# A change to a kernel

A Trainium2 kernel in raw Bass. Each change is traced through the code before it is run; then its result is given, and at the end why.

## The inputs

From the reference program:

~~~python
kernel_name = 'mk_sandwich_d1_jaxref_r8_afa092'
_drawn_inputs = setup_inputs
def setup_inputs(seed: int=0):
    np.random.seed(seed)
    _w = jnp.asarray
    def _L0_attn_setup():
        import jax, jax.numpy as jnp
        import numpy as np
        B, S, E, H = (4, 512, 128, 16)
        D = E // H
        def _phi(x):
            return jax.nn.elu(x) + 1.0
        key = jax.random.key(seed)
        k1, k2, k3 = jax.random.split(key, 3)
        x = jax.random.normal(k1, (B, S, E), dtype=jnp.float32)
        W_qkv = jax.random.normal(k2, (E, 3 * E), dtype=jnp.float32) * E ** (-0.5)
        b_qkv = jnp.zeros((3 * E,), dtype=jnp.float32)
        W_proj = jax.random.normal(k3, (E, E), dtype=jnp.float32) * E ** (-0.5)
        b_proj = jnp.zeros((E,), dtype=jnp.float32)
        return {'x': x, 'W_qkv': W_qkv, 'b_qkv': b_qkv, 'W_proj': W_proj, 'b_proj': b_proj}
    _L0_attn_in = _L0_attn_setup()
    def _L0_ffn_setup():
        import jax, jax.numpy as jnp
        import numpy as np
        EPS = 1e-05
        LN_EPS = 1e-05
        NUM_EXPERTS = 8
        TOP_K = 2
        HIDDEN = 128
        INTER = 256
        def _swiglu(x, wg, wu, wd):
            return jax.nn.silu(x @ wg) * (x @ wu) @ wd
        key = jax.random.key(seed)
        ks = jax.random.split(key, 10)
        B, S, H, I, E = (8, 512, HIDDEN, INTER, NUM_EXPERTS)
        std_h = 1.0 / np.sqrt(H)
        std_i = 1.0 / np.sqrt(I)
        return {'x': jax.random.normal(ks[0], (B, S, H), dtype=jnp.float32), 'ln_scale': jnp.ones((H,), dtype=jnp.float32), 'ln_bias': jnp.zeros((H,), dtype=jnp.float32), 'gate_w': jax.random.normal(ks[1], (E, H), dtype=jnp.float32) * 0.01, 'Wg': jax.random.normal(ks[2], (E, H, I), dtype=jnp.float32) * std_h, 'Wu': jax.random.normal(ks[3], (E, H, I), dtype=jnp.float32) * std_h, 'Wd': jax.random.normal(ks[4], (E, I, H), dtype=jnp.float32) * std_i, 'sWg': jax.random.normal(ks[5], (H, I), dtype=jnp.float32) * std_h, 'sWu': jax.random.normal(ks[6], (H, I), dtype=jnp.float32) * std_h, 'sWd': jax.random.normal(ks[7], (I, H), dtype=jnp.float32) * std_i}
    _L0_ffn_in = _L0_ffn_setup()
    _d = {'L0_attn_x': _L0_attn_in['x'], 'L0_attn_W_qkv': _L0_attn_in['W_qkv'], 'L0_attn_b_qkv': _L0_attn_in['b_qkv'], 'L0_attn_W_proj': _L0_attn_in['W_proj'], 'L0_attn_b_proj': _L0_attn_in['b_proj'], 'L0_ffn_ln_scale': _L0_ffn_in['ln_scale'], 'L0_ffn_ln_bias': _L0_ffn_in['ln_bias'], 'L0_ffn_gate_w': _L0_ffn_in['gate_w'], 'L0_ffn_Wg': _L0_ffn_in['Wg'], 'L0_ffn_Wu': _L0_ffn_in['Wu'], 'L0_ffn_Wd': _L0_ffn_in['Wd'], 'L0_ffn_sWg': _L0_ffn_in['sWg'], 'L0_ffn_sWu': _L0_ffn_in['sWu'], 'L0_ffn_sWd': _L0_ffn_in['sWd']}
    _x0 = _d['L0_attn_x']
    _d['L0_attn_x'] = jax.random.normal(jax.random.fold_in(jax.random.key(seed), 1), (8, 1024, 128), dtype=_x0.dtype)
    del _x0
    return _d
def setup_inputs(seed=0):
    import zlib
    import numpy as np
    out = dict(_drawn_inputs(seed))
    spreads = {'L0_attn_b_qkv': (0.0, 0.1),
     'L0_attn_b_proj': (0.0, 0.1),
     'L0_ffn_ln_scale': (1.0, 0.2),
     'L0_ffn_ln_bias': (0.0, 0.1)}
    factors = {}
    for name, (base, spread) in spreads.items():
        noise = np.random.default_rng([zlib.crc32(name.encode()), seed]).standard_normal(out[name].shape)
        drawn = base * np.exp(spread * noise) if base else spread * noise
        out[name] = jnp.asarray(drawn.astype(out[name].dtype))
    for name, factor in factors.items():
        out[name] = (out[name] * factor).astype(out[name].dtype)
    return out
~~~

## The kernel

This version passes the check below. Parts that the changes do not touch are left out, as marked.

~~~python
import concourse.bass as bass
from concourse import mybir
from contextlib import ExitStack
import itertools
import math
P = 128
E = 128
B, S = 8, 1024
NT = S // P
HEADS, D = 16, 8
INTER = 256
IC = INTER // P
NE = 8
TOK = B * S
W = 2 * P
CAP = TOK + W
ROW = E + 16
UNITS = 2 * TOK // W + NE
SLOTS = NE * CAP + NE * W
PADS = 2 * (NE * W + NE * W)
TILES = 2
WSLOTS = 4
XDEEP = 4
ROW_AT = 3
SLOTS_C = 4
LANES = 4
C_ADD_AT = (9, 14)
C_HELD_ADD_AT = (5, 11)
C_SCALE_ADD_AT = (3, 8)
C_GROUPS = ((0, 1, 8), (1, 2, 8), (3, 2, 8), (5, 2, 6), (7, 1, 4))
C_HELD = 3
QU = 8
GROUPS = UNITS // QU
HALF = QU // 2
HALVES = UNITS // HALF
YB = 4
STORED_FIRST = 2
FIRST = 5
N1 = 32
LAST = 2 * TOK // W + NE - 1
N2 = UNITS - N1
J1 = N1 // QU
SEG = 3 * NE
FIRST_DONE = 48
SECOND_DONE = 64
LN_EPS = 1e-5
EPS = 1e-5
SHIFT = 17
WARM = 24
PHI_NEXT_AT = (20, 23)
PHI_1_AT = (5, 9, 13, 16, 20)
THIRD = 0.375
U_REST = 4
X_STATS_AT = (18, 19, 21, 23, 32, 33, 34, 35)
PHI_AT = (13, 16, 20, 22, 24, 26, 31)
WEIGHTS_AT = (3, 4, 5, 6, 7)
ROUTER_AT = tuple(range(47, 63))
PRODUCTS_AT = (44, 51, 62, 70)
SLOTS_AT = (63, 64, 65, 66)
RANK_AT = 4
FIRST_XNORM = 4
STAGES = 7
LATE = 2
STRAND = 6
SPLIT_STEP = 45
SEVENTH = B - 2
RANKS_OF = {5: SEVENTH, 21: B - 1}
T_AT = (14, 16)
LOGITS_AT = 18
COUNT_AT = 24
X_AHEAD = 3
SLOTS7_FROM = 5
MAIN_FROM = 5
ROUTER_FROM = 18
WEIGHTS_FROM = 21
SLOTS_FROM = 22
TABLE_FROM = 24
U_AFTER = 12
UT_AFTER = (14, 16)
EXP_AFTER = {4: SEVENTH, 20: B - 1}
SCATTER_AFTER = (4, 20)
MID = 8
PADS_AFTER = 26
TABLE2_BY = 27
ROWS_AT = 28
LATE_PRODUCTS_AT = (3, 6, 8, 11)
LATE_NORMS = 3
TABLE1_AT = tuple(range(1, 36, 2))
C_LOAD_AT = (51, 53, 55, 57, 59)
C_FROM = 53
C_STRAND = 3
C_NORM_FROM = {0: 62, 1: 67}
C_NORM_STEP = 2
PACK_AT = 5
XNT_AT = 6
Q_AT = 6
XN_TILES = {1: range(0, 4), 2: range(4, 6), 4: range(6, 8)}
EXP_AT = 5
KEEP = 2 * NT * E + NT
def program(nc, x, w_qkv, b_qkv, w_proj, b_proj, ln_scale, ln_bias, gate_w, wg, wu, wd, swg, swu, swd, out):
    f32, f32r, bf16, i32 = mybir.dt.float32, mybir.dt.float32r, mybir.dt.bfloat16, mybir.dt.int32
    ALU, ACT, AX = mybir.AluOpType, mybir.ActivationFunctionType, mybir.AxisListType
# ... lines 103 to 105 left out
    wgu_dram = nc.dram_tensor("wgu_dram", (NE, P, 2 * INTER), f32, kind="Internal").ap()
    slots_dram = nc.dram_tensor("slots_dram", (SLOTS, ROW), f32, kind="Internal").ap()
    routed_dram = nc.dram_tensor("routed_dram", (2 * TOK + PADS, E), f32, kind="Internal").ap()
    routed_v = routed_dram[0:2 * TOK, :].rearrange("(b p t) f -> b p (t f)", b=B, p=P)
    ctx = ExitStack()
    with ctx:
        def sb(name, shape, dt=f32):
            return ctx.enter_context(nc.sbuf_tensor(name, shape, dt))
        def pb(name):
            return ctx.enter_context(nc.psum_tensor(name, [P, 512], f32))
        def sem(name):
            return ctx.enter_context(nc.semaphore(name))
# ... lines 118 to 121 left out
        swdn = sb("swdn", [P, IC * E])
        ident = sb("ident", [P, P])
        ones = sb("ones", [P, P])
        ones_bf = sb("ones_bf", [P, 512], bf16)
# ... lines 126 to 145 left out
        unit_no = sb("unit_no", [P, UNITS])
        pad_rows = sb("pad_rows", [P, TILES * NE, ROW])
        keep = sb("keep", [P, B, KEEP])
        gu_stage = keep[:, B - 2:B, 0:NE // 2 * 2 * INTER]
# ... lines 150 to 198 left out
        xb = [xn, v1]
        yb = [pk, pqT[:, :].rearrange("p (t n) -> p t n", n=E),
              wgu[0][:, WSLOTS:WSLOTS + 2, :].rearrange("p e n -> p (e n)").rearrange("p (t n) -> p t n", n=E), att]
        xbT = sb("xbT", [P, XDEEP, W])
        yi = sb("yi", [P, 2 * YB, NT], i32)
        other = sb("other", [P, 2 * YB, NT])
        yw = sb("yw", [P, 2 * YB, NT])
        cnt = sb("cnt", [P, NE])
        cnt2 = sb("cnt2", [P, NE])
# ... lines 208 to 214 left out
        through = sb("through", [P, 1 + NE])
# ... lines 216 to 242 left out
        r_c = sb("r_c", [P, 2, 2 * NT])
        bank_t = [pb("bank_t0"), pb("bank_t1")]
        bank_p = [pb("bank_p0"), pb("bank_p1")]
        bank_g = [pb("bank_g0"), pb("bank_g1")]
# ... lines 247 to 260 left out
        gate_ps, up_ps, y_ps, xbT_ps = sem("gate_ps"), sem("up_ps"), sem("y_ps"), sem("xbT_ps")
        cnt_ps = sem("cnt_ps")
        sgate_ps, sup_ps, sy_ps = sem("sgate_ps"), sem("sup_ps"), sem("sy_ps")
        xnT_sb, q_exp, kv_exp, uT_sb, r_done = sem("xnT_sb"), sem("q_exp"), sem("kv_exp"), sem("uT_sb"), sem("r_done")
        xbT_sb = sem("xbT_sb")
        ssilu, sy_sb = sem("ssilu"), sem("sy_sb")
        silu, y_sb = sem("silu"), sem("y_sb")
# ... lines 268 to 280 left out
        res_ready = sem("res_ready")
        lane_out = [sem("lane_out0"), sem("lane_out1"), sem("lane_out2"), sem("lane_out3")]
        pads_in = sem("pads_in")
        xb_in = [sem(f"xb_in{i}") for i in range(QU)]
        y_out = [[sem(f"y_out{i}_{t}") for t in range(TILES)] for i in range(YB)]
        stored = sem("stored")
        minus_set = sem("minus_set")
# ... lines 288 to 291 left out
        def of(b, n, k=0):
            return b * n + k
        def is_int(b):
            return isinstance(b, int)
        def w_unit(i):
            return wgu[0][:, i % WSLOTS, :]
        def pair(b):
            places = [wgu[1][:, i * NE // 2:(i + 1) * NE // 2, :].rearrange("p e n -> p (e n)") for i in range(2)]
            places += [pad_rows[:, :, :].rearrange("p e n -> p (e n)")[:, 0:2 * NT * E], u_rows_[:, :, :, :].rearrange("p a t n -> p (a t n)")[:, 0:2 * NT * E]]
            return places[b % SLOTS_C].rearrange("p (t c n) -> p t c n", c=2, n=E)
        def late(b):
            return is_int(b) and b >= B - LATE
        def uT_at(b):
            return xnT if is_int(b) and b == B - 1 else uT
        def kept(b, a, z):
            return keep[:, ds(b, 1), a:z].rearrange("p b n -> p (b n)")
        def schedule(step):
            for s in range(B):
                step(s, s % 2)
        def u_bank(k, i):
            return bank_t[1 if is_int(k) and k == B - 1 else 1 - i]
        def kv_bank(f, i):
            return ring[(2 * (f % 2) + 2 + i) % 4] if i < 3 else bank_p[0]
        def attn_bank(s, i):
            return bank_p[i] if i < 2 else ring[(2 * (s % 2) + 2 + i) % 4]
        def x_bank(n):
            return bank_t[0 if n < N1 else n % 2]
        def y_bank(n):
            return bank_h[n % 2]
        def has(b):
            return not is_int(b) or 0 <= b < B
        block = ctx.enter_context(nc.Block())
        @block.sync
        def _(sp):
            def load_x(b):
                if b >= 2:
                    sp.wait_ge(x_loaded[b % 2], 16 * (b // 2))
                sp.dma_start(kept(b, 0, NT * E), x_v[b, :, :]).then_inc(x_loaded[b % 2], 16)
            load_x(0)
            sp.dma_start(wqkv[:, :], w_qkv).then_inc(w_loaded, 16)
            for i in range(3):
                sp.dma_start(bias3[i:i + 1, :], b_qkv.rearrange("(a n) -> a n", a=1)).then_inc(w_loaded, 16)
            sp.dma_start(gate_t[:, :], gate_w.rearrange("e f -> f e"), allow_slow_non_contiguous=True).then_inc(w_loaded, 16)
            sp.dma_start(ln_sc[:, :], ln_scale.rearrange("(f a) -> f a", a=1)).then_inc(w_loaded, 16)
            sp.dma_start(ln_bi[:, :], ln_bias.rearrange("(f a) -> f a", a=1)).then_inc(w_loaded, 16)
            load_x(1)
            sp.dma_start(swgu[:, 0:INTER], swg).then_inc(sw_loaded, 16)
            sp.dma_start(swgu[:, INTER:2 * INTER], swu).then_inc(sw_loaded, 16)
            sp.dma_start(swdn[:, :].rearrange("p (c n) -> p c n", c=IC), swd.rearrange("(c p) n -> p c n", p=P)).then_inc(sw_loaded, 16)
            load_x(2)
            load_x(3)
# ... lines 343 to 363 left out
            word = sp.alloc_register("word")
            rows_of_units = slots_dram.rearrange("(n p t) f -> n p t f", p=P, t=TILES)
            def load_word(n):
                sp.reg_load(word, unit_word[0:1, n:n + 1])
                return sp.snap(word, min_val=0, max_val=(SLOTS // W << ROW_AT) - 1)
            def load_weights(n, e):
                sp.dma_start(w_unit(n), wgu_dram[ds(e, 1), :, :].rearrange("e p n -> p (e n)")).then_inc(w_in[n % WSLOTS], 16)
            def load_unit(n, at):
                i = n % QU
                sp.dma_start(xb[i // HALF][:, TILES * (i % HALF):TILES * (i % HALF) + TILES, :],
                             rows_of_units[ds(at, 1), :, :, :].rearrange("n p t f -> (n p) t f")).then_inc(xb_in[i], 16)
            def first_weights(n):
                load_weights(n, sp.value_load(unit_ei[0:1, n:n + 1], min_val=0, max_val=NE - 1))
            def first_rows(n):
                at = sp.value_load(unit_row[0:1, n:n + 1], min_val=0, max_val=(SLOTS // W - 1) << ROW_AT)
                load_unit(n, (at >> ROW_AT).with_bounds(min_val=0, max_val=SLOTS // W - 1))
            def load_pads():
                sp.wait_ge(pads_ready, 1)
                for e in range(NE):
                    row = sp.value_load(pad_i[0:1, e:e + 1], min_val=0, max_val=NE * CAP - W)
                    sp.dma_start(slots_dram[ds(row, W), :].rearrange("(p t) n -> p (t n)", t=TILES),
                                 pad_rows[:, TILES * e:TILES * e + TILES, :].rearrange("p t n -> p (t n)")).then_inc(pads_in, 16)
            def load_pair(b):
                if b >= SLOTS_C:
                    sp.wait_ge(pair_read, b - SLOTS_C + 1)
                sp.dma_start(pair(b).rearrange("p t c n -> p (t c n)"), routed_v[b, :, :]).then_inc(pair_in[b % SLOTS_C], 16)
            def load_last_pair():
                sp.wait_ge(pair_read, B - SLOTS_C)
                for done, at in ((pair_in[(B - 1) % SLOTS_C], slice(0, NT * E)), (pair_in_2, slice(NT * E, 2 * NT * E))):
                    sp.dma_start(pair(B - 1).rearrange("p t c n -> p (t c n)")[:, at], routed_v[B - 1, :, at]).then_inc(done, 16)
            def store(b):
                sp.wait_ge(res_ready, b + 1)
                sp.dma_start(out_v[b, :, :], kept(b, 0, NT * E)).then_inc(stored, 16)
            def store_last():
                mid = NT // 2 * E
                for i, (a, z) in enumerate(((mid, 2 * mid), (0, mid))):
                    sp.wait_ge(res_ready, B + i)
                    sp.dma_start(out_v[B - 1, :, a:z], kept(B - 1, a, z)).then_inc(stored, 16)
            sp.wait_ge(table_ready, 1)
            sp.wait_ge(w_out, 32)
            for n in range(WSLOTS):
                first_weights(n)
            for lane in lane_out:
                sp.wait_ge(lane, 16 * (2 * NT // LANES) * FIRST)
            sp.wait_ge(xnT_ps, 2 * B)
            for n in range(HALF):
                first_rows(n)
            sp.wait_ge(sum_ps, B)
            for n in range(HALF, QU):
                first_rows(n)
            for n in range(LAST - WSLOTS):
                sp.wait_ge(up_ps, n + 1)
                if n + WSLOTS == N1:
                    sp.wait_ge(table_ready, 2)
                number = load_word(n)
                load_weights(n + WSLOTS, (number & (NE - 1)).with_bounds(min_val=0, max_val=NE - 1))
                if n == PADS_AFTER:
                    load_pads()
                if n % HALF == 0:
                    sp.wait_ge(yi_sb, n // HALF + 1)
                if n + QU < N1 or N1 <= n < LAST - QU:
                    load_unit(n + QU, (number >> ROW_AT).with_bounds(min_val=0, max_val=SLOTS // W - 1))
                if n == ROWS_AT:
                    sp.wait_ge(pads_in, 16 * NE)
                    for lane in lane_out:
                        sp.wait_ge(lane, 16 * (2 * NT // LANES) * B)
                if n in (ROWS_AT, ROWS_AT + 1):
                    half = N1 + (n - ROWS_AT) * HALF
                    for i in range(half, half + HALF):
                        first_rows(i)
                if n == C_LOAD_AT[0]:
                    for place in y_out:
                        for done in place:
                            sp.wait_ge(done, 16 * HALF * (FIRST_DONE // HALF // YB))
                if n in C_LOAD_AT:
                    load_pair(C_LOAD_AT.index(n))
            for place in y_out:
                for done in place:
                    sp.wait_ge(done, 16 * HALF * (SECOND_DONE // HALF // YB))
            for b in range(FIRST, B - 1):
                load_pair(b)
            for b in range(STORED_FIRST):
                store(b)
            for place in range(YB):
                for done in y_out[place]:
                    sp.wait_ge(done, 16 * len([n for n in range(LAST) if n // HALF % YB == place]))
            load_last_pair()
            for b in range(STORED_FIRST, B - 1):
# ... lines 452 to 455 left out
        def _(pool):
            g = nc.gpsimd
            n = [0]
            def link(ins):
                n[0] += 1
                ins.then_inc(setup, 1)
            link(g.memset(ident[:, :], 0.0))
            link(g.memset(ones[:, :], 1.0))
            link(g.memset(ones_bf[:, :], 1.0))
# ... lines 465 to 482 left out
            for i in range(QU):
                link(g.memset(powers[:, i:i + 1], float(NE ** i)))
            link(g.memset(unit_e[:, 0:2], 0.0))
            link(g.iota(tok2[:, :].rearrange("p (b t) -> p b t", b=B), [[2 * S, B], [2, NT]], base=0, channel_multiplier=2 * NT, allow_small_or_imprecise_dtypes=True))
            link(g.iota(unit_no[:, :], [[1, UNITS]], base=0, channel_multiplier=0, allow_small_or_imprecise_dtypes=True))
            pool.wait_ge(setup, n[0])
            link(g.affine_select(out=ident[:, :], in_=ident[:, :], compare_op=ALU.not_equal, fill=1.0, base=0, pattern=[[-1, P]], channel_multiplier=1))
            link(g.affine_select(out=tri[:, :], in_=tri[:, :], compare_op=ALU.is_gt, fill=0.0, base=0, pattern=[[1, P]], channel_multiplier=-1))
            link(g.affine_select(out=lower8[:, :, :], in_=lower8[:, :, :], compare_op=ALU.is_ge, fill=0.0, base=0, pattern=[[1, NE], [-1, NE]], channel_multiplier=0))
            link(g.affine_select(out=lower[:, :, :], in_=lower[:, :, :], compare_op=ALU.is_ge, fill=0.0, base=0, pattern=[[1, SEG], [-1, SEG]], channel_multiplier=0))
            link(g.affine_select(out=head_mask[:, :], in_=head_mask[:, :], compare_op=ALU.is_ge, fill=0.0, base=0, pattern=[[-D, HEADS]], channel_multiplier=1))
            pool.wait_ge(setup, n[0])
            g.affine_select(out=head_mask[:, :], in_=head_mask[:, :], compare_op=ALU.is_ge, fill=0.0, base=D - 1, pattern=[[D, HEADS]], channel_multiplier=-1).then_inc(consts, 1)
            pool.wait_ge(zero_rows, 2)
            link(g.iota(spare_rows[:, :, E:E + 1], [[2, TILES * NE], [0, 1]], base=2 * TOK + 2 * NE * W, channel_multiplier=2 * TILES * NE, allow_small_or_imprecise_dtypes=True))
            link(g.iota(pad_rows[:, :, E:E + 1], [[2 * P, TILES * NE], [0, 1]], base=2 * TOK, channel_multiplier=2, allow_small_or_imprecise_dtypes=True))
            pool.wait_ge(setup, n[0])
            pool.sem_inc(spares, 1)
            pool.wait_ge(ew_loaded, 16 * (4 + NE))
            def scatter(k, par):
                pool.wait_ge(slots_ready, k + 1)
                for i in range(2 * NT):
                    t, c = divmod(i, 2)
                    at = k * 2 * NT + i
                    if i % LANES == 0 and at:
                        for lane in lane_out:
                            pool.wait_ge(lane, 16 * (at // LANES))
                    g.indirect_dma_start(slots_dram, bass.IndirectOffsetOnAxis(ap=slot_i[par][:, c * NT + t:c * NT + t + 1], axis=0),
                                         u_row[par][:, t, :], None).then_inc(lane_out[i % LANES], 16)
            def scatter_y(n):
                h, k = n // HALF, n % HALF
                if k == 0:
                    pool.wait_ge(yi_sb, h + 1)
                if 0 < n < N1 and n % 2 == 0:
                    for done in y_out[(n - 1) // HALF % YB]:
                        pool.wait_ge(done, 16 * ((n - 1) // HALF // YB * HALF + (n - 1) % HALF + 1))
                for t in range(TILES):
                    pool.wait_ge(y_sb, TILES * n + t + 1)
                    at = TILES * k + t
                    g.indirect_dma_start(routed_dram, bass.IndirectOffsetOnAxis(ap=yi[:, h % (2 * YB), at:at + 1], axis=0), yb[h % YB][:, at, :], None).then_inc(y_out[h % YB][t], 16)
            for k in range(SEVENTH):
                scatter(k, k % 2)
            for n in range(SCATTER_AFTER[0]):
                scatter_y(n)
            scatter(SEVENTH, SEVENTH % 2)
            for n in range(*SCATTER_AFTER):
                scatter_y(n)
            scatter(B - 1, (B - 1) % 2)
            for n in range(SCATTER_AFTER[1], LAST):
                scatter_y(n)
        @block.tensor
        def _(pe):
            mm = nc.tensor.matmul
            pe.wait_ge(consts, 1)
            def gate_sums():
                pe.wait_ge(setup_ps, 1)
                mm(bank_h[0][:, 0:NE], ones[:, :], gate_s[:, :], start=True, stop=True)
                mm(bank_h[0][:, NE:2 * NE], ln_bi_w[:, :], gate_t[:, :], start=True, stop=True).then_inc(setup_ps, 1)
            def attn(k):
                pe.wait_ge(kvm_sb, k + 1)
# ... lines 543 to 555 left out
            def transpose_xn(f):
                pe.wait_ge(xn_act, of(f, 1, 1))
                for i in range(2):
# ... lines 559 to 570 left out
                    for t in range(4 * i, 4 * i + 4):
                        last = nc.tensor.transpose(bank_t[i][:, (t % 4) * P:(t % 4 + 1) * P], xn[:, t, 0:E], ident[:, :])
                    last.then_inc(xnT_ps, 1)
            def queries(f):
                for i in range(2):
                    pe.wait_ge(xnT_sb, of(f, 2, i + 1))
                    if not is_int(f) or f > 0:
                        pe.wait_ge(att_sb, of(f, 4, i - 1))
                    if f == 0:
                        mm(bank_p[i][:, :], wqkv[:, 0:E], xnT[:, i * 512:(i + 1) * 512], start=True, stop=False)
                        pe.wait_ge(bias_set, 1)
                        mm(bank_p[i][:, :], bias_bf[:, 0:E], ones_bf[:, :], start=False, stop=True).then_inc(q_ps, 1)
                    else:
                        mm(bank_p[i][:, :], bias_bf[:, 0:E], ones_bf[:, :], start=True, stop=False)
                        mm(bank_p[i][:, :], wqkv[:, 0:E], xnT[:, i * 512:(i + 1) * 512], start=False, stop=True).then_inc(q_ps, 1)
            def keys_values(f):
# ... lines 587 to 590 left out
                for i in range(4):
                    if i == 3:
                        pe.wait_ge(pq_sb, 2 * f + 1)
                    for h in range(2):
                        t = 2 * i + h
                        o = kv_bank(f, i)[:, 256 * h:256 * h + 256]
                        mm(o, ones_bf[:, 0:P], bias_bf[:, E:3 * E], start=True, stop=False)
                        last = mm(o, xnT[:, t * P:(t + 1) * P], wqkv[:, E:3 * E], start=False, stop=True)
                    last.then_inc(kv_ps, 1)
            def key_sums(f):
                for t in range(NT):
                    if t % 2 == 0:
                        pe.wait_ge(pk_sb, of(f, 4, t // 2 + 1))
                    last = mm(bank_t[0][:, 0:E + 1], pk[:, t, :], v1[:, t, 0:E + 1], start=t == 0, stop=t == NT - 1)
                last.then_inc(sum_ps, 1)
            def shared(m, par, stage, tiles=range(4)):
                half = 1 if stage in (3, 5, 6) else 0
                H = m * 2 + half
                k = par * 2 + half
                first = is_int(m) and m == 0 and half == 0
                def gate_up(c, which):
                    bank = ring[(k + 2 * c + which) % 4]
                    last = mm(bank[:, :], swgu[:, which * INTER + c * P:which * INTER + (c + 1) * P], uT_at(m)[:, half * 512:(half + 1) * 512], start=True, stop=True)
                    last.then_inc(sup_ps if which else sgate_ps, 1)
                if first and stage == 0:
                    pe.wait_ge(setup_ps, 3)
# ... lines 617 to 634 left out
                if stage in (4, 6):
                    pe.wait_ge(shid_sb, of(m, 4, 2 * half + 2))
                    for t in tiles:
                        for c in range(IC):
                            last = mm(ring[k % 4][:, t * P:(t + 1) * P], hid_s[:, half, c, t * P:(t + 1) * P], swdn[:, c * E:(c + 1) * E], start=c == 0, stop=c == IC - 1)
                    if t == 3:
                        last.then_inc(sy_ps, 1)
            def transpose_u(k, par, uses):
                for i in uses:
                    pe.wait_ge(u_act if i else u_dve, of(k, 1, 1))
                    if i == 1 and has(k + 1):
                        pe.wait_ge(kvm_sb, of(k, 1, 2))
                    if i == 1 and k == B - 1:
                        pe.wait_ge(uT_sb, 2 * k + 1)
                    for t in range(4 * i, 4 * i + 4):
                        last = nc.tensor.transpose(u_bank(k, i)[:, (t % 4) * P:(t % 4 + 1) * P], u_row[par][:, t, 0:E], ident[:, :])
                    last.then_inc(uT_ps, 1)
            def logits(k):
                for t in range(NT):
                    if t % 4 == 0:
                        pe.wait_ge(uT_sb, of(k, 2, t // 4 + 1))
                    last = mm(bank_t[1][:, t * NE:(t + 1) * NE], uT_at(k)[:, t * P:(t + 1) * P], gate_c[:, :], start=True, stop=True)
                last.then_inc(logit_ps, 1)
            def ranks(m):
                pe.wait_ge(oh_ready, of(m, 1, 1))
                o = bank_t[1]
                if m in (FIRST, B - 1):
                    mm(o[:, 128:128 + NE], ones_bf[:, 0:P], total_bf[:, :], start=True, stop=True)
                oh = oh_bf[:, :, :].rearrange("p t e -> p (t e)")
                mm(o[:, 64:128], tri[:, :], oh, start=True, stop=False)
                for s in range(1, NT):
                    mm(o[:, 64 + s * NE:128], ones_bf[:, 0:P], oh[:, 0:(NT - s) * NE], start=False, stop=False)
                mm(o[:, 64:128], ones_bf[:, 0:P], total_bf[:, :].unsqueeze(1).to_broadcast([P, NT, NE]), start=False, stop=True).then_inc(rank_ps, 1)
# ... lines 668 to 691 left out
            def late_stages(m):
                for stage in range(STAGES):
                    shared(m, m % 2, stage)
            def last_batch(n):
                m = B - 1
                if n in T_AT:
                    transpose_u(m, m % 2, [T_AT.index(n)])
                if n == LOGITS_AT:
                    pe.wait_ge(uT_sb, 2 * B)
                    logits(m)
                if n in RANKS_OF:
                    ranks(RANKS_OF[n])
                if n == COUNT_AT:
                    pe.wait_ge(oh_ready, B + 1)
                    mm(bank_t[1][:, 128:128 + NE], ones_bf[:, 0:P], total_bf[:, :], start=True, stop=True).then_inc(cnt_ps, 1)
            for _ in range(WARM):
                mm(bank_h[1][:, 0:P], ident[:, :], ident[:, :], start=True, stop=True)
            transpose_xn(0)
            pe.wait_ge(w_loaded, 16 * 7)
            queries(0)
            gate_sums()
            keys_values(0)
            pe.wait_ge(sw_loaded, 16 * 3)
            schedule(step)
            pe.wait_ge(table_ready, 1)
            pack_reg = pe.alloc_register("pack")
            def load_pack(j):
                pe.reg_load(pack_reg, unit_pack[0:1, ds(j, 1)])
            def group_experts():
                at = {i: 3 * (i if i >= 0 else QU + 2 + i) for i in range(-2, QU)}
                number = pe.snap(pack_reg, min_val=0, max_val=(1 << 3 * (QU + 2)) - 1)
                return {i: ((number >> at[i]) & (NE - 1)).with_bounds(min_val=0, max_val=NE - 1) for i in at}
            def transpose_x(x_bank_, i, j):
                k = i % QU
                pe.wait_ge(xb_in[k], (j + i // QU) * 16 + 16)
                for t in range(TILES):
                    last = nc.tensor.transpose(x_bank_[:, t * P:(t + 1) * P], xb[k // HALF][:, TILES * (k % HALF) + t, 0:E], ident[:, :])
                last.then_inc(xbT_ps, 1)
            def gate_up(j, n_, i, first):
                pe.wait_ge(w_in[i % WSLOTS], j * (16 * QU // WSLOTS) + 16 * (i // WSLOTS) + 16)
                for bank, which, done, read in ((bank_g, 0, gate_ps, silu), (bank_p, 1, up_ps, hid_sb)):
                    if not first or i >= 2:
                        pe.wait_ge(read, n_ - 1)
                    for c in range(IC):
                        last = mm(bank[i % 2][:, c * W:(c + 1) * W], w_unit(i)[:, which * INTER + c * P:which * INTER + (c + 1) * P], xbT[:, i % XDEEP, :], start=True, stop=True)
                    last.then_inc(done, 1)
            def down(n_, i, e, first):
                if not first:
                    pe.wait_ge(y_sb, TILES * n_ - TILES)
                bank = bank_h[i % 2]
                for t in range(TILES):
                    for c in range(IC):
                        last = mm(bank[:, t * E:(t + 1) * E], hid[:, i % XDEEP, c * W + t * P:c * W + (t + 1) * P],
                                  wdn[:, ds(e, 1), c * E:(c + 1) * E].rearrange("p e n -> p (e n)"), start=c == 0, stop=c == IC - 1)
                last.then_inc(y_ps, 1)
            def group(j, one, first, final, downs_from=0):
                e = group_experts()
                units = LAST - (GROUPS - 1) * QU if final and not one else QU
                for i in range(units):
                    n_ = j * QU + i
                    if one:
                        last_batch(n_)
                    if not (final and i >= units - X_AHEAD):
                        pe.wait_ge(xbT_sb, n_ + 3 if one else n_ + 2)
                        transpose_x(bank_t[0 if one else (i + X_AHEAD) % 2], i + X_AHEAD, j)
                    pe.wait_ge(xbT_sb, n_ + 1)
                    gate_up(j, n_, i, first)
                    if i == PACK_AT and not final:
                        load_pack(j + 1)
                    if i >= (2 if first else downs_from):
                        down(n_ - 2, (i - 2) % QU, e[i - 2], first and one and i < 4)
                return e
            def drain(j, e, units=QU):
                for i in (units - 2, units - 1):
                    n_ = j * QU + i
                    pe.wait_ge(hid_sb, n_ + 1)
                    down(n_, i, e[i], False)
            load_pack(0)
            pe.wait_ge(sy_sb, 2 * (B - LATE))
            pe.wait_ge(att_sb, 4 * B)
            pe.wait_ge(uT_sb, 2 * (B - 1))
            for n in range(X_AHEAD):
                if n:
                    pe.wait_ge(xbT_sb, n)
                transpose_x(bank_t[0], n, 0)
            for j in range(J1):
                e = group(j, True, j * QU in (0, MID), j == J1 - 1)
                if (j + 1) * QU == MID:
                    drain(j, e)
                    pe.wait_ge(silu, MID)
                    pe.wait_ge(y_sb, TILES * MID)
                    late_stages(B - 2)
                    pe.wait_ge(sy_sb, 2 * (B - 1))
            pe.wait_ge(hid_sb, N1 - 1)
            down(N1 - 2, QU - 2, e[QU - 2], False)
            pe.wait_ge(table_ready, 2)
            load_pack(J1)
            for n in range(X_AHEAD):
                if n >= 2:
                    pe.wait_ge(xbT_sb, N1 + n - 1)
                transpose_x(bank_t[n % 2], n, J1)
            group(J1, False, False, False, 1)
            with pe.Fori(J1 + 1, GROUPS - 1) as j:
                group(j, False, False, False)
            e = group(GROUPS - 1, False, False, True)
            drain(GROUPS - 1, e, LAST - (GROUPS - 1) * QU)
            pe.wait_ge(silu, LAST)
            pe.wait_ge(y_sb, TILES * LAST)
            late_stages(B - 1)
        @block.scalar
        def _(act):
            A = nc.scalar.activation
            def xnT_of(f):
                for i in range(2):
                    act.wait_ge(xnT_ps, of(f, 2, i + 1))
                    A(xnT[:, i * 512:(i + 1) * 512], bank_t[i][:, :], ACT.Copy).then_inc(xnT_sb, 1)
            def exps_q(f):
                for i in range(2):
                    act.wait_ge(q_ps, of(f, 2, i + 1))
                    A(q_e[:, i, :], bank_p[i][:, :], ACT.Exp, bias=minus1[:, 0:1]).then_inc(q_exp, 1)
            def exps_kv(f):
                for i in range(4):
                    act.wait_ge(kv_ps, of(f, 4, i + 1))
                    o = kv_bank(f, i)[:, :].rearrange("p (h n) -> p h n", h=2)
                    A(v1[:, 2 * i:2 * i + 2, 0:E], o[:, :, E:2 * E], ACT.Copy)
                    A(k_e[:, i, :, :], o[:, :, 0:E], ACT.Exp, bias=minus1[:, 0:1]).then_inc(kv_exp, 1)
            def silu_of(n):
                act.wait_ge(gate_ps, n + 1)
                A(act_g[n % XDEEP], bank_g[n % 2][:, :], ACT.Silu).then_inc(silu, 1)
            def u_of(k, par):
                act.wait_ge(norm_done, of(k, 1, 3))
                for t in range(NT // 2, NT):
                    ins = A(u_row[par][:, t, 0:E], kept(k, t * E, (t + 1) * E), ACT.Identity, bias=nb_r[par][:, t:t + 1], scale=r_r[par][:, NT + t:NT + t + 1])
                ins.then_inc(u_act, 1)
            def xn_of(f, par, tiles):
                act.wait_ge(norm_done, of(f, 1, 1))
                for t in tiles:
                    ins = A(xn[:, t, 0:E], kept(f, t * E, (t + 1) * E), ACT.Identity, bias=nb_r[par][:, NT + t:NT + t + 1], scale=r_r[par][:, 2 * NT + t:2 * NT + t + 1])
                if t == (NT - 1 if f else NT // 2 - 1):
                    ins.then_inc(xn_act, 1)
            def router_exp(m):
                act.wait_ge(r_ready, of(m, 1, 1))
                A(r_exp[:, :, :], r_in[:, :, :], ACT.Exp).then_inc(r_done, 1)
            def uT_of(k, i):
                if i:
                    A(u_row[k % 2][:, :, E], tok2[:, k * NT:(k + 1) * NT], ACT.Copy)
                act.wait_ge(uT_ps, of(k, 2, i + 1))
                A(uT_at(k)[:, i * 512:(i + 1) * 512], u_bank(k, i)[:, :], ACT.Copy).then_inc(uT_sb, 1)
            def step(s, par):
                if has(s):
# ... lines 842 to 861 left out
            def shared(m, par, stage):
                half = 1 if stage in (3, 5, 6) else 0
                k = par * 2 + half
                if stage in (0, 2, 3, 5):
                    c = 1 if stage in (2, 5) else 0
                    act.wait_ge(sgate_ps, of(m, 4, 2 * half + c + 1))
                    if not (is_int(m) and m == 0 and half == 0):
                        act.wait_ge(shid_sb, of(m, 4, 2 * half + c - 1))
                    A(act_s[:, c, :], ring[(k + 2 * c) % 4][:, :], ACT.Silu).then_inc(ssilu, 1)
                if stage in (4, 6):
                    act.wait_ge(sy_ps, of(m, 2, half + 1))
                    A(kept(m, (NT + 4 * half) * E, (NT + 4 * half + 4) * E), ring[k % 4][:, :], ACT.Copy).then_inc(sy_sb, 1)
            def late_stages(m):
                for stage in range(STAGES):
                    shared(m, m % 2, stage)
            def last_batch(n):
                m = B - 1
                if n == U_AFTER:
                    u_of(m, m % 2)
                if n in UT_AFTER:
                    uT_of(m, UT_AFTER.index(n))
                if n in EXP_AFTER:
                    router_exp(EXP_AFTER[n])
            act.wait_ge(minus_set, 1)
            act.wait_ge(consts, 1)
            A(warm[:, :], minus1[:, 0:1], ACT.Exp)
            n_zero = TILES * NE * ROW
            for rows in (spare_rows, pad_rows[:, :, :]):
                A(rows.rearrange("p e n -> p (e n)"), minus1[:, 0:1].to_broadcast([P, n_zero]), ACT.Copy, scale=0.0).then_inc(zero_rows, 1)
            xn_of(0, 0, range(NT // 2))
            xnT_of(0)
            schedule(step)
            def x_of(n):
                act.wait_ge(xbT_ps, n + 1)
                A(xbT[:, n % XDEEP, :], x_bank(n)[:, 0:W], ACT.Copy).then_inc(xbT_sb, 1)
            def y_of(n):
                h, k = n // HALF, n % HALF
                act.wait_ge(y_ps, n + 1)
                if k == 0:
                    if h >= YB:
                        for done in y_out[h % YB]:
                            act.wait_ge(done, 16 * HALF * (h // YB))
                    else:
                        act.wait_ge((sum_ps, attn_ps, setup_ps, x1_done)[h], (B, 4 * B, 3, B)[h])
                for t in range(TILES):
                    at = TILES * k + t
                    A(yb[h % YB][:, at, :], y_bank(n)[:, t * E:(t + 1) * E], ACT.Copy, scale=yw[:, h % (2 * YB), at:at + 1]).then_inc(y_sb, 1)
            def c_norm(g):
                first, batches, act_tiles = C_GROUPS[g]
                act.wait_ge(rc_ready, g + 1)
                for h in range(batches):
                    for t in range(act_tiles):
                        y = kept(first + h, (NT + t) * E, (NT + t + 1) * E)
                        at = slice(h * NT + t, h * NT + t + 1)
                        ins = A(y, y, ACT.Identity, bias=shift[:, g % 2, at], scale=r_c[:, g % 2, at])
                        if t == act_tiles - 1:
                            ins.then_inc(y_normed, 1)
                        yield
            def units():
                for n in range(X_AHEAD):
                    x_of(n)
                for n in range(LAST):
                    if n == MID:
# ... lines 925 to 928 left out
                        act.wait_ge(shid_sb, 4 * (B - 1))
                    if not N1 <= n + X_AHEAD < N1 + X_AHEAD and n + X_AHEAD < LAST:
                        x_of(n + X_AHEAD)
                    silu_of(n)
                    if n >= 2 and n not in (MID, MID + 1, N1):
                        y_of(n - 2)
                    if n == N1 - 1:
                        y_of(n - 1)
                        for k in range(N1, N1 + X_AHEAD):
                            x_of(k)
                    last_batch(n)
# ... lines 940 to 958 left out
        def _(dv):
            v = nc.vector
            base, n = [0], [0]
            def inc(ins):
                n[0] += 1
                ins.then_inc(dve, 1)
                return n[0]
            def wait(k=None):
                dv.wait_ge(dve, base[0] + (n[0] if k is None else k))
            def link(ins):
                inc(ins)
                wait()
# ... lines 971 to 995 left out
            def tile_stats(src, st):
                for t in range(NT):
                    k = inc(v.bn_stats(st(t), src(t)))
                    if t < NT - 1:
                        yield
                return k
            def moments(st, mean2, sums, gap, var, eps, k):
                wait(k)
# ... lines 1004 to 1047 left out
            def phi(f):
# ... lines 1049 to 1060 left out
                v.tensor_tensor(kvm[:, 0:E].rearrange("p (h m) -> p h m", m=D), bank_t[0][:, 0:E].rearrange("p (h m) -> p h m", m=D),
                                head_mask[:, :].unsqueeze(2).to_broadcast([P, HEADS, D]), ALU.mult)
                v.tensor_scalar(kvm[:, E:E + HEADS], head_mask[:, :], bank_t[0][:, E:E + 1], None, ALU.mult).then_inc(kvm_sb, 1)
                yield
            def hidden(n):
                dv.wait_ge(silu, n + 1)
                dv.wait_ge(up_ps, n + 1)
                v.tensor_tensor(hid[:, n % XDEEP, :], act_g[n % XDEEP], bank_p[n % 2][:, :], ALU.mult).then_inc(hid_sb, 1)
            def products(m, par):
                for half in range(2):
                    for c in range(2):
                        count = of(m, 4, 2 * half + c + 1)
                        dv.wait_ge(ssilu, count)
                        dv.wait_ge(sup_ps, count)
                        if not (is_int(m) and m == 0):
                            dv.wait_ge(sy_ps, of(m, 2, half - 1))
                        v.tensor_tensor(hid_s[:, half, c, :], act_s[:, c, :], ring[(par * 2 + half + 2 * c + 1) % 4][:, :], ALU.mult).then_inc(shid_sb, 1)
                        yield
            def attention(f):
                for i in range(4):
# ... lines 1081 to 1085 left out
                    for h in range(2):
                        last = v.tensor_tensor(att[:, 2 * i + h, :].rearrange("p (h m) -> p h m", m=D), a[:, h, 0:E].rearrange("p (h m) -> p h m", m=D),
                                               zr[:, i % 2, h, :].unsqueeze(2).to_broadcast([P, HEADS, D]), ALU.mult)
                    last.then_inc(att_sb, 1)
                    yield
                dv.wait_ge(att_sb, of(f, 4, 4))
            def residual(k, par):
                x1 = kept(k, 0, NT * E).rearrange("p (t n) -> p t n", n=E)
                for t in range(NT):
                    last = v.scalar_tensor_tensor(out=x1[:, t, :], in0=att[:, t, :], scalar=r_a[:, t:t + 1], in1=kept(k, t * E, (t + 1) * E), op0=ALU.mult, op1=ALU.add)
                    if t < NT - 1:
                        yield
                last.then_inc(x1_done, 1)
                v.scalar_tensor_tensor(out=kept(k, 2 * NT * E, KEEP), in0=mean_a[:, :], scalar=-0.5, in1=r_a[:, :], op0=ALU.mult, op1=ALU.mult)
                yield
                dv.wait_ge(x1_done, of(k, 1, 1))
                dv.sem_inc(dve_passed, 1)
                yield from tile_stats(lambda t: x1[:, t, :], lambda t: st_r[par][:, t, :])
            def x_stats(g, par):
                dv.wait_ge(x_loaded[par], (g - par) * 8 + 16)
                dv.sem_inc(dve_passed, 1)
                yield from tile_stats(lambda t: kept(g, t * E, (t + 1) * E), lambda t: st_r[par][:, NT + t, :])
                yield
            def norms(k, g, par):
# ... lines 1110 to 1121 left out
                if k is not None and (not is_int(k) or k >= 2):
                    for lane in lane_out:
                        dv.wait_ge(lane, 16 * (2 * NT // LANES) * (k - 1))
                    dv.sem_inc(dve_passed, 1)
                v.scalar_tensor_tensor(out=nb_r[par][:, a:z], in0=mean_r[:, a:z], scalar=-0.5, in1=r_r[par][:, NT + a:NT + z], op0=ALU.mult, op1=ALU.mult).then_inc(norm_done, 1)
                yield
            def u_rows(k, par):
                dv.wait_ge(norm_done, of(k, 1, 3))
                dv.sem_inc(dve_passed, 1)
                for t in range(NT // 2):
                    last = v.tensor_scalar(u_row[par][:, t, 0:E], kept(k, t * E, (t + 1) * E), r_r[par][:, NT + t:NT + t + 1], nb_r[par][:, t:t + 1], ALU.mult, ALU.add)
                    if t < NT // 2 - 1:
                        yield
                last.then_inc(u_dve, 1)
                yield
                c = inc(v.tensor_tensor(r_4[:, :], ve_r[:, NT:2 * NT], r_r[par][:, NT:2 * NT], ALU.mult))
# ... lines 1138 to 1142 left out
            def att_norm(f):
                k = yield from tile_stats(lambda t: att[:, t, :], lambda t: st_a[:, t, :])
                yield from moments(st_a[:, :, :], mean_a[:, :], sum_a[:, :], gap_a[:, :], ve_a[:, :], E * LN_EPS, k)
                yield from rsqrt(r_a[:, :], ve_a[:, :], nt_a[:, :])
            def bc(a):
                return a.unsqueeze(2).to_broadcast([P, NT, NE])
            def per_e(a):
                return a.unsqueeze(1).to_broadcast([P, NT, NE])
# ... lines 1151 to 1216 left out
            def slots(m, par):
                dv.wait_ge(rank_ps, of(m, 1, 1))
                wait(total_at[0])
                if m == FIRST:
                    v.tensor_copy(cnt[:, :], bank_t[1][:, 128:128 + NE]).then_inc(count1, 1)
                if m == B - 1:
                    inc(v.tensor_copy(cnt2[:, :], bank_t[1][:, 128:128 + NE]))
                v.tensor_tensor(pos[:, :, :], bank_t[1][:, 64:128].rearrange("p (t e) -> p t e", e=NE), per_e(region[:, :]), ALU.add).then_inc(rank_read, 1)
                c = inc(v.tensor_tensor(total[:, :], total[:, :], total_new[:, :], ALU.add))
                yield
# ... lines 1227 to 1238 left out
            def main(s, par):
                if has(s - 1):
                    yield from residual(s - 1, 1 - par)
                    yield from norms(s - 1, s + 1 if has(s + 1) else None, 1 - par)
                    yield from u_rows(s - 1, 1 - par)
                if has(s):
                    yield from attention(s)
                    yield from att_norm(s)
            def x_first(g, par):
                yield from x_stats(g, par)
                yield from norms(None, g, par)
                if g == 1:
                    yield from x_stats(g + 1, 1 - par)
            def nothing():
                return iter(())
# ... lines 1254 to 1371 left out
            def closing(m, tail):
                yield from slots(m, m % 2)
                for _ in tail:
                    yield
                dv.wait_ge(slots_ready, B)
                v.tensor_copy(total_bf[:, :], total[:, :]).then_inc(oh_ready, 1)
                yield
            def second_last(m):
                yield from slots(m, m % 2)
                yield from weights(m, m % 2)
            def some(strand, count):
                for _ in range(count):
                    next(strand)
                    yield
# ... lines 1386 to 1413 left out
            for t in range(NT // 2, NT):
                last = v.tensor_scalar(xn[:, t, 0:E], kept(0, t * E, (t + 1) * E), r_r[0][:, 2 * NT + t:2 * NT + t + 1], nb_r[0][:, NT + t:NT + t + 1], ALU.mult, ALU.add)
            last.then_inc(xn_dve, 1)
            for _ in weights_setup():
                pass
# ... lines 1419 to 1425 left out
            def tails(h):
# ... lines 1427 to 1430 left out
                if h >= 2 * YB:
                    for done in y_out[h % YB]:
                        dv.wait_ge(done, 16 * HALF * (h // YB - 1))
                own = unit_ef[:, h * HALF:(h + 1) * HALF].unsqueeze(2).to_broadcast([P, HALF, TILES])
                c = inc(v.tensor_tensor(other[:, place, :].rearrange("p (u t) -> p u t", t=TILES), x_[:, :, E + 1].rearrange("p (u t) -> p u t", t=TILES), own, ALU.not_equal))
# ... lines 1436 to 1446 left out
            def unit(n):
                if n % HALF == 0:
                    for _ in tails(n // HALF):
                        pass
                hidden(n)
# ... lines 1452 to 1466 left out
            def last_sums():
# ... lines 1468 to 1470 left out
                for h, done, count in ((0, pair_in[b % SLOTS_C], 16 * (b // SLOTS_C + 1)), (1, pair_in_2, 16)):
                    at = slice(h * NT // 2, (h + 1) * NT // 2)
                    dv.wait_ge(done, count)
                    v.tensor_tensor(pair(b)[:, at, 0, :], pair(b)[:, at, 0, :], pair(b)[:, at, 1, :], ALU.add).then_inc(pair_sum, 1)
                    dv.wait_ge(pair_sum, B + h)
# ... lines 1476 to 1493 left out
            def c_norm(g):
                first, batches, act_tiles = C_GROUPS[g]
                dv.wait_ge(rc_ready, g + 1)
                for h in range(batches):
                    for t in range(act_tiles, NT):
                        y = kept(first + h, (NT + t) * E, (NT + t + 1) * E)
                        at = slice(h * NT + t, h * NT + t + 1)
                        inc(v.tensor_scalar(y, y, r_c[:, g % 2, at], shift[:, g % 2, at], ALU.mult, ALU.add))
            def c_add(g, k):
                first, batches, _ = C_GROUPS[g]
                for b in range(first, first + batches):
                    wait(k)
                    dv.wait_ge(y_normed, b + 1)
                    v.tensor_tensor(kept(b, 0, NT * E), kept(b, 0, NT * E), kept(b, NT * E, 2 * NT * E), ALU.add).then_inc(res_ready, 1)
                    yield
# ... lines 1509 to 1561 left out
            dv.wait_ge(sy_ps, 2 * (B - LATE))
            def strand(n_):
                steps = STRAND
                while pieces and n_ >= pieces[0][0] and steps:
                    steps -= 1
                    if next(pieces[0][1], pieces) is pieces:
                        assert n_ < pieces[0][2]
                        pieces.pop(0)
# ... lines 1570 to 1587 left out
_INS = ['L0_attn_x', 'L0_attn_W_qkv', 'L0_attn_b_qkv', 'L0_attn_W_proj', 'L0_attn_b_proj', 'L0_ffn_ln_scale',
        'L0_ffn_ln_bias', 'L0_ffn_gate_w', 'L0_ffn_Wg', 'L0_ffn_Wu', 'L0_ffn_Wd', 'L0_ffn_sWg', 'L0_ffn_sWu', 'L0_ffn_sWd']
def kernel(**inputs):
# ... lines 1591 to 1596 left out
    for name in _INS:
        a = _np.ascontiguousarray(inputs[name])
        arrays[f"in_{name}"] = a
        args.append(nc.dram_tensor(f"in_{name}", a.shape, _mybir.dt.from_np(a.dtype), kind="ExternalInput").ap())
    args.append(nc.dram_tensor("out_dram", (B, S, E), _mybir.dt.float32, kind="ExternalOutput").ap())
# ... lines 1602 to 1605 left out
~~~

## The check

Each version is built for the chip and then run in the instruction-level simulator with its race detector on. The run must end, and the outputs must be finite and agree with the reference within bounds. A version can fail by a data race, a semaphore race, a deadlock, NaN or inf, wrong values, a read of memory that it has not written, or a refusal by the build. The simulator fills memory that was never written with NaN and refuses most reads of bytes that still belong to an earlier tile.

## Change 1, to the kernel above

~~~diff
--- before.py
+++ after.py
@@ -314,8 +314,8 @@
             return ring[(2 * (f % 2) + 2 + i) % 4] if i < 3 else bank_p[0]
         def attn_bank(s, i):
             return bank_p[i] if i < 2 else ring[(2 * (s % 2) + 2 + i) % 4]
-        def x_bank(n):
-            return bank_t[0 if n < N1 else n % 2]
+        def x_place(n):
+            return bank_t[0][:, n % 2 * W:(n % 2 + 1) * W] if n < N1 else bank_t[n % 2][:, 0:W]
         def y_bank(n):
             return bank_h[n % 2]
         def has(b):
@@ -721,11 +721,11 @@
                 at = {i: 3 * (i if i >= 0 else QU + 2 + i) for i in range(-2, QU)}
                 number = pe.snap(pack_reg, min_val=0, max_val=(1 << 3 * (QU + 2)) - 1)
                 return {i: ((number >> at[i]) & (NE - 1)).with_bounds(min_val=0, max_val=NE - 1) for i in at}
-            def transpose_x(x_bank_, i, j):
+            def transpose_x(place, i, j):
                 k = i % QU
                 pe.wait_ge(xb_in[k], (j + i // QU) * 16 + 16)
                 for t in range(TILES):
-                    last = nc.tensor.transpose(x_bank_[:, t * P:(t + 1) * P], xb[k // HALF][:, TILES * (k % HALF) + t, 0:E], ident[:, :])
+                    last = nc.tensor.transpose(place[:, t * P:(t + 1) * P], xb[k // HALF][:, TILES * (k % HALF) + t, 0:E], ident[:, :])
                 last.then_inc(xbT_ps, 1)
             def gate_up(j, n_, i, first):
                 pe.wait_ge(w_in[i % WSLOTS], j * (16 * QU // WSLOTS) + 16 * (i // WSLOTS) + 16)
@@ -752,8 +752,8 @@
                     if one:
                         last_batch(n_)
                     if not (final and i >= units - X_AHEAD):
-                        pe.wait_ge(xbT_sb, n_ + 3 if one else n_ + 2)
-                        transpose_x(bank_t[0 if one else (i + X_AHEAD) % 2], i + X_AHEAD, j)
+                        pe.wait_ge(xbT_sb, n_ + 2)
+                        transpose_x(x_place((i + X_AHEAD) % 2 + (0 if one else N1)), i + X_AHEAD, j)
                     pe.wait_ge(xbT_sb, n_ + 1)
                     gate_up(j, n_, i, first)
                     if i == PACK_AT and not final:
@@ -771,9 +771,9 @@
             pe.wait_ge(att_sb, 4 * B)
             pe.wait_ge(uT_sb, 2 * (B - 1))
             for n in range(X_AHEAD):
-                if n:
-                    pe.wait_ge(xbT_sb, n)
-                transpose_x(bank_t[0], n, 0)
+                if n >= 2:
+                    pe.wait_ge(xbT_sb, n - 1)
+                transpose_x(x_place(n), n, 0)
             for j in range(J1):
                 e = group(j, True, j * QU in (0, MID), j == J1 - 1)
                 if (j + 1) * QU == MID:
@@ -789,7 +789,7 @@
             for n in range(X_AHEAD):
                 if n >= 2:
                     pe.wait_ge(xbT_sb, N1 + n - 1)
-                transpose_x(bank_t[n % 2], n, J1)
+                transpose_x(x_place(N1 + n), n, J1)
             group(J1, False, False, False, 1)
             with pe.Fori(J1 + 1, GROUPS - 1) as j:
                 group(j, False, False, False)
@@ -893,7 +893,7 @@
             schedule(step)
             def x_of(n):
                 act.wait_ge(xbT_ps, n + 1)
-                A(xbT[:, n % XDEEP, :], x_bank(n)[:, 0:W], ACT.Copy).then_inc(xbT_sb, 1)
+                A(xbT[:, n % XDEEP, :], x_place(n), ACT.Copy).then_inc(xbT_sb, 1)
             def y_of(n):
                 h, k = n // HALF, n % HALF
                 act.wait_ge(y_ps, n + 1)
~~~

### Trace

**Step 1. The hunks.**
- Hunk 1: `x_bank(n)` becomes `x_place(n)`. For n < N1 = 32 it returns columns `n % 2 * W` to `(n % 2 + 1) * W` of `bank_t[0]`, with W = 256. For n ≥ 32 it returns `bank_t[n % 2][:, 0:W]`.
- Hunk 2: `transpose_x` takes `place` and writes `place[:, t*P:(t+1)*P]`, t = 0, 1. The `xb_in[k]` wait and the `xbT_ps` increment are unchanged.
- Hunk 3: in `group`, the TensorE wait on `xbT_sb` for `one` goes from `n_ + 3` to `n_ + 2`. The target becomes `x_place((i + X_AHEAD) % 2 + (0 if one else N1))`.
- Hunk 4: the first prologue waits `xbT_sb >= n - 1` for n ≥ 2, where it waited `>= n` for n ≥ 1. The target is `x_place(n)`.
- Hunk 5: the second prologue targets `x_place(N1 + n)`.
- Hunk 6: ScalarE `x_of(n)` reads `x_place(n)` into `xbT[:, n % XDEEP, :]`.

**Step 2. Shapes and legality.**
`pb` allocates `[P, 512]` f32, which is 2048 bytes per partition, one bank. The halves are columns 0:256 (bytes 0 to 1023) and 256:512 (bytes 1024 to 2047), on all 128 partitions.
Each transpose writes 128 fp32 columns at offsets 0, 128, 256 or 384, inside the bank and 4-byte aligned. TensorE writes PSUM and ScalarE reads it, both allowed. The copy moves [128, 256] into a [128, 256] slice of `xbT`.
No tensor is added, so SBUF and PSUM use stays as it was. No reference to `x_bank` remains in the printed lines. Parts of `units` and `step` are left out and are not judged here.

**Step 3. Do writer and reader name the same columns?**
In `group` with `one`, the unit transposed is u = n_ + 3 = 8j + i + 3, and the place is `x_place((i + 3) % 2)`. QU = 8 is even, so (i + 3) % 2 = u % 2.
- j = 0, i = 0: u = 3, written to 256:512, and `x_of(3)` reads 256:512.
- j = 1, i = 5: u = 16, written to 0:256, and `x_of(16)` reads 0:256.
- j = 3 (final): transposes stop after i = 4, u = 31, columns 256:512, matched by `x_of(31)`.

The prologue writes units 0, 1, 2 to halves 0, 1, 0. Every `x_of(u)` follows `act.wait_ge(xbT_ps, n + 1)`, whose increment sits on the last transpose of unit u. The Trainium skill, "PSUM — Partial Sum Buffer", states that matmuls complete in program order, so both 128-column pieces have landed. Columns 256:512 are written by unit 1 before `x_of(1)` reads them, which rules out an unwritten read.

**Step 4. Is a half overwritten before its copy ends?**
`xbT_sb` rises by one at the end of each `x_of`, so value c means units 0 to c−1 are copied. Unit u reuses the half of unit u−2 and needs c ≥ u−1.
- Prologue n = 2: waits `n - 1` = 1, unit 0 copied.
- n_ = 0, u = 3: waits 2, unit 1 copied.
- n_ = 13, u = 16: waits 15, unit 14 copied.
- n_ = 28, u = 31: waits 30, unit 29 copied.

At the level of bytes, `pe.wait_ge(xbT_sb, n_ + 2)` closes the reuse.

**Step 5. Is the bank shared between two engines at one time?**
The two halves are one bank, `bank_t[0]`, across all four quadrants. The same skill page states that two engines on one bank and quadrant collide even at different addresses. It reports a TensorE write against a ScalarE read raising the error at disjoint columns too, and its rule is to guard by bank, not by address.

First prologue, by hand:
- n = 0: TensorE waits `xb_in[0] >= 16`, writes columns 0:256, and `xbT_ps` becomes 1.
- ScalarE `x_of(0)` waits `xbT_ps >= 1` and reads columns 0:256.
- n = 1: `if n >= 2` is false, so no `xbT_sb` wait is made. TensorE waits only `xb_in[1] >= 16`, a DMA semaphore raised by `first_rows(1)`, and writes columns 256:512.

Does anything place that write after `x_of(0)`? The old line `pe.wait_ge(xbT_sb, 1)` did, and it is gone. The SP loads for `xb_in[0..3]` are issued together, with no wait on `xbT_sb`.
Does anything place it before the read? `x_of(0)` needs only `xbT_ps >= 1`, while unit 1 signals value 2. The write of unit 1 and the read of unit 0 are unordered in both directions, in the same bank.

The loop repeats the pattern:
- n = 2 waits 1, while `x_of(1)` may be reading 256:512 as TensorE writes 0:256.
- n_ = 0 waits 2, and unit 3 is written while `x_of(2)` may still run. The following `pe.wait_ge(xbT_sb, n_ + 1)` asks for 1 and comes after the transpose.
- n_ = 13 waits 15, and unit 16 overlaps `x_of(15)`.
- n_ = 28 waits 30, and unit 31 overlaps `x_of(30)`.

The old value `n_ + 3` = u required unit u−1 to be copied, which kept ScalarE out of the bank. That is 31 unordered pairs, for u = 1 to 31.

**Step 6. The second phase, n ≥ 32.**
`x_place(N1 + n)` equals `bank_t[n % 2][:, 0:256]`, since 32 is even. That is the old target, and the waits `N1 + n - 1` and `n_ + 2` are the old ones. Here neighbouring units sit in different banks: unit 35 goes to `bank_t[1]` after `xbT_sb >= 34` (unit 33 copied), while `x_of(34)` reads `bank_t[0]`.
At the boundary, unit 32 writes `bank_t[0]` with no `xbT_sb` wait of its own. `pe.wait_ge(xbT_sb, n_ + 1)` at n_ = 31 has already required 32, so `x_of(31)` is complete. In the `Fori` body the argument uses only the Python integer i, so `n < N1` is decided at build time.

**Step 7. Other users of the upper half of `bank_t[0]`.**
`transpose_u` writes columns 0:512 of `u_bank(k, 1)` = `bank_t[0]` for k < B−1, and `uT_of` reads them. `pe.wait_ge(uT_sb, 2 * (B - 1))`, value 14, covers the last such read (k = 6, i = 1) before the prologue. For k = 7, `u_bank` returns `bank_t[1]`. `logits`, `ranks` and the count matmul also use `bank_t[1]`.
`transpose_xn` reads and `key_sums` results precede `att_sb >= 4 * B` only through lines partly left out (`phi`, `keys_values`, `step`). The verdict does not rest on them.

**Step 8. Deadlock and semaphore counts.**
The TensorE waits were only lowered or removed, so no new cycle can form. Increments of `xbT_ps` and `xbT_sb` keep their number and their single source engine, so each wait value still names one increment. The destination `xbT[:, n % 4, :]` is still protected from the ScalarE side: `x_of(u)` waits `xbT_ps >= u + 1`, and transpose u follows `gate_up` of unit u−4 on TensorE in matmul order.

**Step 9. Weighing.**
Shapes, indices, byte-level reuse and counts all hold. The one fault found is in step 5: a TensorE write and a ScalarE read of the same bank with no semaphore between them. The missing order is in the program on every schedule, first at prologue n = 1 against `x_of(0)`. Wrong values would be possible only after that. The columns are disjoint, so a detector working on bytes alone would miss it, but the check counts a PSUM bank conflict as a data race. The forecast is a data race on `bank_t[0]`.

Verdict before the run: it fails with a data race (chance of passing: 10 in 100).

### Result

The version failed with a data race.

~~~text
PsumBankConflict: PSUM bank conflict (core 0): PE WRITE(bank_t0) and the earlier Activation READ(bank_t0) both use PSUM bank 0, partitions 0-31, and nothing orders them: the earlier instruction is Activation instruction #251 and engine PE is only synchronized with Activation instructions through #250.
Prior Instruction I-6331 : ACT Activation wait:S[xbT_ps]>=1 out=[dt.float32@xbT_set:[[1024, 128], [1, 256]]] in=[dt.float32@bank_t0_set:[[512, 128], [1, 256]], 0, 1, 0] func=ActivationFunctionType.Copy  update:S[xbT_sb]++1
Current Instruction I-3899 :  PE Matmult wait:S[xb_in1]>=16 out=[dt.float32@bank_t0_set+256:[[512, 128], [1, 128]]] in=[dt.float32@ident_set:[[128, 128], [1, 128]], dt.float32@xn_set+288:[[1152, 128], [1, 128]]] start_tensor_calc=True stop_tensor_calc=True is_transpose=True tile_size=(128, 128) tile_position=(0, 0) 
~~~

## Why change 1 failed

Another version passed the same check. Against the failing version (the hunks that bear on the fault; 4 others are left out):

~~~diff
--- before.py
+++ after.py
@@ -314,8 +315,8 @@
             return ring[(2 * (f % 2) + 2 + i) % 4] if i < 3 else bank_p[0]
         def attn_bank(s, i):
             return bank_p[i] if i < 2 else ring[(2 * (s % 2) + 2 + i) % 4]
-        def x_place(n):
-            return bank_t[0][:, n % 2 * W:(n % 2 + 1) * W] if n < N1 else bank_t[n % 2][:, 0:W]
+        def x_bank(n):
+            return bank_t[0 if n < N1 else n % 2]
         def y_bank(n):
             return bank_h[n % 2]
         def has(b):
@@ -752,8 +752,8 @@
                     if one:
                         last_batch(n_)
                     if not (final and i >= units - X_AHEAD):
-                        pe.wait_ge(xbT_sb, n_ + 2)
-                        transpose_x(x_place((i + X_AHEAD) % 2 + (0 if one else N1)), i + X_AHEAD, j)
+                        pe.wait_ge(xbT_sb, n_ + 3 if one else n_ + 2)
+                        transpose_x(bank_t[0 if one else (i + X_AHEAD) % 2], i + X_AHEAD, j)
                     pe.wait_ge(xbT_sb, n_ + 1)
                     gate_up(j, n_, i, first)
                     if i == PACK_AT and not final:
@@ -771,9 +771,9 @@
             pe.wait_ge(att_sb, 4 * B)
             pe.wait_ge(uT_sb, 2 * (B - 1))
             for n in range(X_AHEAD):
-                if n >= 2:
-                    pe.wait_ge(xbT_sb, n - 1)
-                transpose_x(x_place(n), n, 0)
+                if n:
+                    pe.wait_ge(xbT_sb, n)
+                transpose_x(bank_t[0], n, 0)
             for j in range(J1):
                 e = group(j, True, j * QU in (0, MID), j == J1 - 1)
                 if (j + 1) * QU == MID:
@@ -893,7 +893,7 @@
             schedule(step)
             def x_of(n):
                 act.wait_ge(xbT_ps, n + 1)
-                A(xbT[:, n % XDEEP, :], x_place(n), ACT.Copy).then_inc(xbT_sb, 1)
+                A(xbT[:, n % XDEEP, :], x_bank(n)[:, 0:W], ACT.Copy).then_inc(xbT_sb, 1)
             def y_of(n):
                 h, k = n // HALF, n % HALF
                 act.wait_ge(y_ps, n + 1)
~~~

The rule comes from the Trainium skill, "PSUM — Partial Sum Buffer", and the message applies it: two engines may not touch one bank and quadrant unordered, even at different columns.

For n < N1, `x_place(n)` alternates between columns 0:256 and 256:512 of the single bank `bank_t[0]`. With `if n >= 2:` in the first prologue, unit 1 no longer waits on `xbT_sb`. ScalarE I-6331, `x_of(0)`, waits `xbT_ps >= 1` and reads columns 0:256. TensorE I-3899, unit 1's first transpose, waits `xb_in1 >= 16` and writes at `bank_t0_set+256`. TensorE is synchronized through #250 and the read is #251, so the pair is unordered. In `group`, `n_ + 2` leaves the same gap for most of units 3 to 31, though not for unit 11 (not run; the check stopped at unit 1).

The passing kernel also shares `bank_t[0]`. There `if n: pe.wait_ge(xbT_sb, n)` and `n_ + 3 if one` hold each transpose until the previous unit's copy has finished. The repair restores those waits together with `x_bank`, which orders the accesses and so cures the fault.

A chip would be harmed whenever the two accesses overlap in time: the skill page reports `PSUM_COLLISION` (status 1004) for this pairing at disjoint columns, with colliding reads mostly returning wrong data.

The trace in hindsight. Step 5 decided it. It named the exact pair in the message: the prologue transpose for n = 1, waiting on `xb_in[1] >= 16`, against `x_of(0)` in `bank_t[0]`. Step 5's count of 31 unordered pairs, u = 1 to 31, is false. Unit 11 is transposed at n_ = 8, after `pe.wait_ge(silu, MID)`, and `silu_of(7)` follows `x_of(10)` on ScalarE, so that pair is ordered and the count is at most 30. Units 8 and 24 follow the `oh_ready` wait in `ranks`, and whether that wait orders them rests on left-out lines. The result bears out step 9 on disjoint columns: for two engines in one PSUM bank the checker reports by bank and partition group, not by bytes. Step 7's remark on `transpose_xn` and `key_sums`, and step 2's remark on `x_bank` references, rested on left-out lines and were marked so. The later pairs were not run.

To carry over. When a change double-buffers a PSUM buffer and lowers the writer's wait by one, check that the two buffers lie in different banks or quadrants. Two column halves of one `[P, 512]` f32 tensor are one bank, so the TensorE write and the other half's reader must still be ordered.
